# A change to a kernel

A Trainium2 kernel in Tile. Each change is traced through the code before it is run; then its result is given, and at the end why.

## The inputs

From the reference program:

~~~python
kernel_name = 'mk_cond_seq_d4_seqx_r4_36b2bd'
~~~

The reference program's inputs, by name, type and shape:

~~~text
x: float32 [64, 64, 256]
cond_256: float32 [64, 64]
L0_cond_norm_w: float32 [256, 64]
L0_cond_up_w: float32 [2048, 256]
L0_cond_down_w: float32 [256, 1024]
L1_cond_attn_gamma_w: float32 [256, 64]
L1_cond_attn_beta_w: float32 [256, 64]
L1_cond_W_q: float32 [256, 256]
L1_cond_W_k: float32 [256, 256]
L1_cond_W_v: float32 [256, 256]
L1_cond_W_o: float32 [256, 256]
L1_cond_attn_alpha_w: float32 [256, 64]
L1_cond_ffn_gamma_w: float32 [256, 64]
L1_cond_ffn_beta_w: float32 [256, 64]
L1_cond_gate_w: float32 [1024, 256]
L1_cond_hidden_w: float32 [1024, 256]
L1_cond_out_w: float32 [256, 1024]
L1_cond_out_b: float32 [256]
L1_cond_ffn_alpha_w: float32 [256, 64]
L2_cond_weight: float32 [256]
L2_cond_bias: float32 [256]
L2_cond_lin_w: float32 [256, 64]
L2_cond_lin_b: float32 [256]
L3_cond_Wd: float32 [128, 256]
L3_cond_bd: float32 [128]
L3_cond_Wu: float32 [256, 128]
L3_cond_bu: float32 [256]
L3_cond_Wdd: float32 [32768, 64]
L3_cond_bdd: float32 [32768]
L3_cond_Wdu: float32 [32768, 64]
L3_cond_bdu: float32 [32768]
~~~

## The kernel

This version passes the check below. Parts that the changes do not touch are left out, as marked.

~~~python
from contextlib import ExitStack
import concourse.bass as bass
import concourse.tile as tile
from concourse import mybir
from concourse.masks import make_identity
from concourse._compat import with_exitstack
F32 = mybir.dt.float32
F32R = mybir.dt.float32r
BF16 = mybir.dt.bfloat16
AF = mybir.ActivationFunctionType
ALU = mybir.AluOpType
AX = mybir.AxisListType
PSUM = bass.MemoryType.PSUM
DRAM = bass.MemoryType.DRAM
P = 128
NB = 64
L = 64
D = 256
NTOK = NB * L
T = 512
NBLK = NTOK // T
BB = T // L
TT = T // P
FF = 1024
# ... lines 25 to 33 stand in the diff
    i = 0
    for _ in main[0]:
        i += 1
        for k, (g, cnt) in enumerate(others):
            while done[k] < cnt * i // n:
                if next(g, None) is None:
                    done[k] = cnt
                    break
                done[k] += 1
    for g, _ in others:
        for _ in g:
            pass
@with_exitstack
def tile_kernel(ctx: ExitStack, tc, xT, x, condT, cw, upT, downT, qkvT, woT, ghT, outT_w,
                vecs, rows, g1, g2, out):
    nc = tc.nc
# ... lines 50 to 56 stand in the diff
        return ps[0].tile([P, 512], F32, tag=tag, bufs=bufs, name=f"{name}_{uid[0]}")
    x1d = dram.tile([NTOK, D], F32, name="x1d")
    x2d = dram.tile([NTOK, D], F32, name="x2d")
    alphad = dram.tile([2, NB, D], F32, name="alphad")
    s1d = dram.tile([2, NB, 128, BN], F32, name="s1d")
    s2d = dram.tile([2, NB, 64, D], F32, name="s2d")
    ident = const.tile([P, P], F32, name="ident")
    make_identity(nc, ident)
    nhalf = const.tile([P, TT], F32, name="nhalf")
    nc.gpsimd.memset(nhalf, -0.5)
    ones = const.tile([P, P], F32, name="ones")
    nc.gpsimd.memset(ones, 1.0)
    par = const.tile([P, 2], F32, name="par")
    part = const.tile([P, 1], mybir.dt.int32, name="part")
    nc.gpsimd.iota(part, pattern=[[0, 1]], base=0, channel_multiplier=1)
    pbit = const.tile([P, 1], mybir.dt.int32, name="pbit")
    nc.vector.tensor_scalar(pbit, part, 16, None, ALU.bitwise_and)
    pf = const.tile([P, 1], F32, name="pf")
    nc.vector.tensor_copy(pf, pbit)
    nc.vector.tensor_scalar(par[:, 1:2], pf, 1.0 / 16.0, None, ALU.mult)
    nc.vector.tensor_scalar(par[:, 0:1], pf, -1.0 / 16.0, 1.0, ALU.mult, ALU.add)
    ct = const.tile([64, NB], F32, name="ct")
    nc.sync.dma_start(out=ct, in_=condT)
    cwt = const.tile([64, 8, D], F32, name="cwt")
    nc.sync.dma_start(out=cwt, in_=cw)
    vc = const.tile([P, 7, 2], F32, name="vc")
    nc.scalar.dma_start(out=vc, in_=vecs)
    bo_tm = const.tile([P, D], F32, name="bo_tm")
    nc.scalar.dma_start(out=bo_tm, in_=rows[0:1, :].broadcast_to([P, D]))
    cv = const.tile([P, 8, 2, NB], F32, name="cv")
    for v in range(8):
        pb = bank("cv")
        for c in range(2):
            nc.tensor.matmul(pb[:, c * NB:(c + 1) * NB], lhsT=cwt[:, v, c * P:(c + 1) * P], rhs=ct,
                             start=True, stop=True)
        src = pb[:, 0:2 * NB].rearrange("p (c b) -> p c b", c=2)
        if v == V_NORM:
            nc.vector.tensor_scalar(cv[:, v], src, 1.0, None, ALU.add)
        elif v == V_LIN:
            th = const.tile([P, 2, NB], F32, name="th")
            for c in range(2):
                nc.scalar.activation(th[:, c], src[:, c], AF.Tanh, bias=vc[:, 3, c:c + 1])
                nc.vector.tensor_scalar(th[:, c], th[:, c], vc[:, 2, c:c + 1], vc[:, 1, c:c + 1],
                                        ALU.add, ALU.mult)
                nc.vector.tensor_scalar(cv[:, v, c], th[:, c], vc[:, 2, c:c + 1], None, ALU.add)
        else:
            nc.vector.tensor_copy(cv[:, v], src)
    w2 = const.tile([P, 2], F32, name="w2")
    nc.vector.tensor_tensor(w2, vc[:, 1, :], vc[:, 1, :], ALU.mult)
    for i, v in enumerate((V_AA, V_FA)):
        pb = bank("al")
        nc.tensor.matmul(pb[:NB, :D], lhsT=ct, rhs=cwt[:, v, :], start=True, stop=True)
        al = const.tile([NB, D], F32, name=f"al{i}")
        nc.vector.tensor_copy(al, pb[:NB, :D])
        nc.sync.dma_start(out=alphad[i], in_=al)
    gl = const.tile([66, NB], F32, name="gl")
    nc.scalar.mul(gl[0:64], ct, 0.1)
    nc.vector.memset(gl[64:66], 1.0)
    nc.vector.memset(gl[64:65], 0.1)
    stage = ctx.enter_context(tc.tile_pool(name="stage", bufs=2))
    def split_in(name, src, kc, n):
        hi = wts.tile([P, kc, n], F32R, name=f"{name}_hi")
        lo = wts.tile([P, kc, n], F32R, name=f"{name}_lo")
        step = 512 if n % 512 == 0 else 256
        v = src.rearrange("(c p) n -> p c n", p=P)
        for c in range(kc):
            for j in range(0, n, step):
                uid[0] += 1
                st = stage.tile([P, 512], F32, tag="st", name=f"st{uid[0]}")
                nc.sync.dma_start(out=st[:, :step], in_=v[:, c, j:j + step])
                nc.scalar.copy(hi[:, c, j:j + step], st[:, :step])
                nc.vector.tensor_tensor(lo[:, c, j:j + step], st[:, :step],
                                        hi[:, c, j:j + step].bitcast(F32), ALU.subtract)
        return hi, lo
    def mm3(out, l, r, first, last):
        nc.tensor.matmul(out, lhsT=l[0], rhs=r[0], start=first, stop=False)
        nc.tensor.matmul(out, lhsT=l[0], rhs=r[1], start=False, stop=False)
        nc.tensor.matmul(out, lhsT=l[1], rhs=r[0], start=False, stop=last)
    def rsqrt(pool, ss, scale, eps, name):
        ms = pool.tile([P, TT], F32, tag="ms", name=f"ms_{name}")
        nc.gpsimd.tensor_scalar(ms, ss, scale, eps, ALU.mult, ALU.add)
        rs = pool.tile([P, TT], F32, tag="rs", name=f"rs_{name}")
        nc.gpsimd.tensor_tensor(rs, ms, nhalf, ALU.pow)
        return rs
    def bc(v, c, b0):
        return cv[:, v, c, b0:b0 + BB].unsqueeze(2).broadcast_to([P, BB, L])
    def b3(ap):
        return ap.rearrange("p (b l) -> p b l", l=L)
    def gen_steps(pool):
        for which, (g, sd) in enumerate(((g1, s1d), (g2, s2d))):
            sflat = sd.rearrange("s b x y -> s b (x y)")
            W = 512
            for k in range(16384 // W):
                gt = pool.tile([66, 2, W], F32, tag="gt", bufs=2, name=f"gt{which}_{k}")
                nc.scalar.dma_start(out=gt, in_=g.rearrange("k (s r) -> k s r", s=2)[:, :, k * W:(k + 1) * W])
                stg = pool.tile([P, W], F32, tag="stg", bufs=2, name=f"stg{which}_{k}")
                for j in range(W // 512):
                    pb = bank("gen")
# ... lines 155 to 157 left out
                    if j % 2 == 0:
                        nc.scalar.copy(stg[:, j * 512:(j + 1) * 512], pb)
                    else:
                        nc.vector.tensor_copy(stg[:, j * 512:(j + 1) * 512], pb)
                    yield True
                for s in range(2):
                    nc.scalar.dma_start(out=sflat[s, :, k * W:(k + 1) * W], in_=stg[s * 64:(s + 1) * 64, :])
    def l0_steps(pool, up, wq, wm):
        blk, til = {}, {}
        def prep(i):
            t0, b0 = i * T, i * BB
            xf = pool.tile([P, 2, T], F32, tag="xf", bufs=1, name=f"xf{i}")
            nc.sync.dma_start(out=xf, in_=xT.rearrange("(c p) t -> p c t", p=P)[:, :, t0:t0 + T])
            xt = pool.tile([P, TT, D], F32, tag="xt", bufs=2, name=f"xt{i}")
            nc.sync.dma_start(out=xt, in_=x[t0:t0 + T, :].rearrange("(t p) d -> p t d", p=P))
            ss = pool.tile([P, TT], F32, tag="ss", bufs=2, name=f"ss{i}")
            for t in range(TT):
                junk = pool.tile([P, D], F32, tag="junk", bufs=1, name=f"junk{i}_{t}")
                nc.scalar.activation(junk, xt[:, t], AF.Square, accum_out=ss[:, t:t + 1])
            rs = rsqrt(pool, ss, 1.0 / D, 1e-6, f"l0_{i}")
            xh = pool.tile([P, 2, T], F32R, tag="xh", bufs=2, name=f"xh{i}")
            xl = pool.tile([P, 2, T], F32R, tag="xl", bufs=2, name=f"xl{i}")
            for c in range(2):
                xs = pool.tile([P, T], F32, tag="xs", bufs=2, name=f"xs{i}_{c}")
                nc.vector.tensor_tensor(b3(xs), b3(xf[:, c]), bc(V_NORM, c, b0), ALU.mult)
                nc.scalar.copy(xh[:, c], xs)
                nc.vector.tensor_tensor(xl[:, c], xs, xh[:, c].bitcast(F32), ALU.subtract)
            x1 = pool.tile([P, TT, D], F32, tag="x1", bufs=2, name=f"x1_{i}")
            blk[i] = (xt, rs, xh, xl, x1)
        def upper(g_, ch):
            i, t = divmod(g_, TT)
            xt, rs, xh, xl, x1 = blk[i]
            ts = slice(t * P, (t + 1) * P)
            if ch == 0:
                til[g_] = pool.tile([P, FF], F32, tag="h", bufs=2, name=f"h{g_}")
            h = til[g_]
            pg, pv = bank("pg"), bank("pv")
            for dst, off in ((pg, FF), (pv, 0)):
                o = off + ch * 512
                for c in range(2):
                    mm3(dst, (xh[:, c, ts], xl[:, c, ts]),
                        (up[0][:, c, o:o + 512], up[1][:, c, o:o + 512]), c == 0, c == 1)
            g = pool.tile([P, 512], F32, tag="g", bufs=2, name=f"g{g_}_{ch}")
            nc.scalar.activation(g, pg, AF.Gelu, scale=rs[:, t:t + 1])
            nc.vector.scalar_tensor_tensor(h[:, ch * 512:(ch + 1) * 512], pv, rs[:, t:t + 1], g,
                                           ALU.mult, ALU.mult)
        def quant(g_):
            h = til[g_]
            am = pool.tile([P, 4], F32, tag="am", bufs=4, name=f"am{g_}")
            nc.vector.tensor_reduce(am[:, 0:1], h, AX.X, ALU.max, apply_absolute_value=True)
            nc.vector.tensor_scalar(am[:, 1:2], am[:, 0:1], 1e-5, 1.0 / 127.0, ALU.max, ALU.mult)
            nc.vector.reciprocal(am[:, 2:3], am[:, 1:2])
            nc.vector.tensor_scalar(am[:, 3:4], am[:, 1:2], wm, None, ALU.mult)
            hm = pool.tile([P, FF], F32, tag="hm", bufs=1, name=f"hm{g_}")
            nc.vector.tensor_scalar(hm, h, am[:, 2:3], MAGIC, ALU.mult, ALU.add)
            q = pool.tile([P, FF], BF16, tag="q", bufs=2, name=f"q{g_}")
            nc.vector.tensor_scalar(q, hm, -MAGIC, 127.0, ALU.add, ALU.min)
            qt = pool.tile([P, 8, P], BF16, tag="qt", bufs=3, name=f"qt{g_}")
            nc.sync.dma_start_transpose(out=qt, in_=q)
            til[g_] = (am, qt)
        def lower(g_):
            i, t = divmod(g_, TT)
            xt, rs, xh, xl, x1 = blk[i]
            am, qt = til.pop(g_)
            py = bank("py")
            for f in range(8):
                nc.tensor.matmul(py[:, :D], lhsT=qt[:, f, :], rhs=wq[:, f, :], start=f == 0, stop=f == 7)
            nc.vector.scalar_tensor_tensor(x1[:, t], py[:, :D], am[:, 3:4], xt[:, t], ALU.mult, ALU.add)
            if t == TT - 1:
                t0 = i * T
                nc.sync.dma_start(out=x1d[t0:t0 + T, :].rearrange("(t p) d -> p t d", p=P), in_=x1)
                del blk[i]
        n = NBLK * TT
        prep(0)
        for g_ in range(n + 2):
            if g_ < n:
                upper(g_, 0)
                yield True
                upper(g_, 1)
                if g_ % TT == 1 and g_ // TT + 1 < NBLK:
                    prep(g_ // TT + 1)
                quant(g_)
# ... lines 240 to 246 stand in the diff
        up = split_in("up", upT, 2, 2 * FF)
        wts = keep
        wq = upw.tile([P, 8, D], BF16, name="wq")
        wd = [pool.tile([P, 4, D], F32, tag="h", bufs=2, name=f"wd{j}") for j in range(2)]
        sa = const.tile([P, 2], F32, name="sa")
        dv = downT.rearrange("(f p) d -> p f d", p=P)
        for j in range(2):
            nc.sync.dma_start(out=wd[j], in_=dv[:, 4 * j:4 * j + 4, :])
            wj = pool.tile([P, 4, D], F32, tag="hm", bufs=1, name=f"wj{j}")
            nc.scalar.activation(wj, wd[j], AF.Abs, accum_out=sa[:, j:j + 1])
        sb = const.tile([P, 4], F32, name="sb")
        nc.vector.tensor_tensor(sb[:, 0:1], sa[:, 0:1], sa[:, 1:2], ALU.add)
        pb = bank("wm")
        nc.tensor.matmul(pb[:, 0:1], lhsT=ones, rhs=sb[:, 0:1], start=True, stop=True)
        nc.vector.tensor_scalar(sb[:, 1:2], pb[:, 0:1], 1.0 / (FF * D), 1e-5, ALU.mult, ALU.max)
        nc.vector.reciprocal(sb[:, 2:3], sb[:, 1:2])
        wm = sb[:, 1:2]
        for j in range(2):
            wj = pool.tile([P, 4, D], F32, tag="hm", bufs=1, name=f"wk{j}")
            nc.vector.tensor_scalar(wj, wd[j], sb[:, 2:3], MAGIC, ALU.mult, ALU.add)
            nc.vector.tensor_scalar(wj, wj, -MAGIC, 1.0, ALU.add, ALU.min)
            nc.vector.tensor_scalar(wq[:, 4 * j:4 * j + 4, :], wj, -1.0, None, ALU.max)
        drive((l0_steps(pool, up, wq, wm), NBLK * TT * 2), (gen_steps(pool), 64))
    qkv = split_in("qkv", qkvT, 2, 3 * D)
# ... lines 271 to 278 stand in the diff
            nc.scalar.activation(junk, x1[:, t], AF.Square, accum_out=ss[:, t:t + 1])
        rs = rsqrt(pool, ss, 1.0 / D, 1e-6, f"{name}{i}")
        xn = pool.tile([P, TT, D], F32, tag="xn", bufs=1, name=f"xn{name}{i}")
        for t in range(TT):
# ... lines 283 to 443 stand in the diff
            for tp in range(TT // 2):
# ... lines 445 to 450 stand in the diff
                    nc.vector.bn_stats(st[:, t], x3[:, t])
                    nc.vector.bn_aggr(mv[:, t], st[:, t])
# ... lines 453 to 503 stand in the diff
           L1_cond_hidden_w, L1_cond_out_w, L1_cond_out_b, L1_cond_ffn_alpha_w, L2_cond_weight,
           L2_cond_bias, L2_cond_lin_w, L2_cond_lin_b, L3_cond_Wd, L3_cond_bd, L3_cond_Wu,
           L3_cond_bu, L3_cond_Wdd, L3_cond_bdd, L3_cond_Wdu, L3_cond_bdu):
    import numpy as np
    import concourse.bacc as bacc
    from concourse.bass_utils import run_bass_kernel_spmd
    def col(v):
        v = np.asarray(v)
        if v.shape[0] == P:
            return np.stack([v, v], axis=1)
        return v.reshape(2, P).T
    xa = np.asarray(x).reshape(NTOK, D)
    cws = [L0_cond_norm_w, L1_cond_attn_gamma_w, L1_cond_attn_beta_w, L1_cond_attn_alpha_w,
           L1_cond_ffn_gamma_w, L1_cond_ffn_beta_w, L1_cond_ffn_alpha_w, L2_cond_lin_w]
    wv = np.asarray(L1_cond_W_v).reshape(8, 2, 16, D).transpose(1, 0, 2, 3).reshape(D, D)
    qkvT = np.concatenate([np.asarray(L1_cond_W_q).T, np.asarray(L1_cond_W_k).T, wv.T], axis=1)
    ghT = np.concatenate([np.asarray(L1_cond_gate_w).T, np.asarray(L1_cond_hidden_w).T], axis=1)
    vecs = np.stack([col(v) for v in (L1_cond_out_b, L2_cond_weight, L2_cond_bias, L2_cond_lin_b,
                                      L3_cond_bu, L3_cond_bd, L3_cond_bu)], axis=1)
    def gmat(w, b, base, n0, n1):
        wt = np.asarray(w).reshape(n0, n1, 64).transpose(2, 1, 0).reshape(64, n0 * n1)
        bt = np.asarray(b).reshape(n0, n1).T.reshape(1, n0 * n1)
        return np.concatenate([wt, bt, np.asarray(base).T.reshape(1, n0 * n1)], axis=0)
    arrays = {
        "xT": xa.T, "x": xa, "condT": np.asarray(cond_256).T,
        "cw": np.stack([np.asarray(w).T for w in cws], axis=1),
        "upT": np.asarray(L0_cond_up_w).T, "downT": np.asarray(L0_cond_down_w).T,
        "qkvT": qkvT, "woT": np.asarray(L1_cond_W_o).T, "ghT": ghT,
        "outT_w": np.asarray(L1_cond_out_w).T, "vecs": vecs,
        "rows": np.asarray(L1_cond_out_b).reshape(1, D),
        "g1": gmat(L3_cond_Wdd, L3_cond_bdd, L3_cond_Wd, BN, D),
        "g2": gmat(L3_cond_Wdu, L3_cond_bdu, L3_cond_Wu, D, BN),
    }
    arrays = {k: np.ascontiguousarray(v) for k, v in arrays.items()}
    nc = bacc.Bacc("TRN2", target_bir_lowering=False, num_devices=1)
    args = {k: nc.dram_tensor(f"in_{k}", v.shape, mybir.dt.from_np(v.dtype), kind="ExternalInput").ap()
            for k, v in arrays.items()}
    args["out"] = nc.dram_tensor("out_y", (D, NTOK), F32, kind="ExternalOutput").ap()
    with tile.TileContext(nc) as tc:
        tile_kernel(tc, **args)
    r = run_bass_kernel_spmd(nc, [{f"in_{k}": v for k, v in arrays.items()}], core_ids=[0])
    got = r.results[0]["out_y"]
    return np.ascontiguousarray(np.asarray(got).T.reshape(NB, L, D))
~~~

## The check

Each version is built for the chip and then run in the instruction-level simulator with its race detector on. The run must end, and the outputs must be finite and agree with the reference within bounds. A version can fail by a data race, a semaphore race, a deadlock, NaN or inf, wrong values, a read of memory that it has not written, or a refusal by the build. The simulator fills memory that was never written with NaN and refuses most reads of bytes that still belong to an earlier tile. Tile gives a tile its slot at its first write; tiles of one tag take their slots in the order in which the code first writes them, while other ready work may be reordered; a deadlock over slots is found when the kernel is built. The race detector takes semaphore waits and drains, with what follows from them, as order. Queue order serves between TensorE's matmuls and transposes, except in the row-tile case below; on another engine it does not order a compute instruction's write after an earlier compute instruction's read, whatever the distance. It also counts as data races, when nothing orders them, two engines on one PSUM bank and 32-partition quadrant, reads included; two matmuls from different row tiles of one tiling mode into one bank and quadrant; and two Pool instructions in which different Q7 cores both read or both write the same 16 partitions, the cores being counted from each operand's start partition. A wait on an engine's compute instruction covers its earlier compute instructions. Most reads of SBUF or PSUM bytes last written under another tensor's name are refused, padding included.

## Change 1, to the kernel above

~~~diff
--- before.py
+++ after.py
@@ -25,9 +25,6 @@
 BN = 128
 MAGIC = 12582912.0
 V_NORM, V_AG, V_AB, V_AA, V_FG, V_FB, V_FA, V_LIN = range(8)
-def interleave(*gens):
-    runs = [list(g) for g in gens]
-    return runs
 def drive(main, *others):
     n = max(1, main[1])
     done = [0] * len(others)
@@ -50,7 +47,8 @@
     const = ctx.enter_context(tc.tile_pool(name="const", bufs=1))
     wts = ctx.enter_context(tc.tile_pool(name="wts", bufs=1))
     dram = ctx.enter_context(tc.tile_pool(name="dram", bufs=1, space=DRAM))
-    ps = [ctx.enter_context(tc.tile_pool(name="ps", bufs=8, space=PSUM))]
+    ph1 = ExitStack()
+    ps = [ph1.enter_context(tc.tile_pool(name="ps1", bufs=8, space=PSUM))]
     uid = [0]
     def bank(name="b", tag="bank", bufs=8):
         uid[0] += 1
@@ -240,7 +238,7 @@
             if g_ >= 2:
                 lower(g_ - 2)
             yield True
-    with ExitStack() as ph:
+    with ph1 as ph:
         pool = ph.enter_context(tc.tile_pool(name="p1", bufs=1))
         upw = ph.enter_context(tc.tile_pool(name="upw", bufs=1))
         keep, wts = wts, upw
@@ -271,8 +269,7 @@
     wo = split_in("wo", woT, 2, D)
     gh = split_in("gh", ghT, 2, 2 * FF)
     wout = split_in("wout", outT_w, 8, D)
-    def norm_fm(pool, x1, i, vg, vb, name):
-        b0 = i * BB
+    def norm_tm(pool, x1, i, name):
         ss = pool.tile([P, TT], F32, tag="ss", bufs=2, name=f"ss{name}{i}")
         for t in range(TT):
             junk = pool.tile([P, D], F32, tag="junk", bufs=1, name=f"junk{name}{i}_{t}")
@@ -283,161 +280,211 @@
             nc.vector.tensor_scalar(xn[:, t], x1[:, t], rs[:, t:t + 1], None, ALU.mult)
         xh = pool.tile([P, 2, T], F32R, tag="xh", bufs=2, name=f"xh{name}{i}")
         xl = pool.tile([P, 2, T], F32R, tag="xl", bufs=2, name=f"xl{name}{i}")
-        for c in range(2):
-            pt = bank("pt")
-            for t in range(TT):
-                nc.tensor.transpose(pt[:, t * P:(t + 1) * P], xn[:, t, c * P:(c + 1) * P], ident)
-            xg = pool.tile([P, T], F32, tag="xg", bufs=2, name=f"xg{name}{i}_{c}")
-            nc.vector.tensor_tensor(b3(xg), b3(pt), bc(vg, c, b0), ALU.mult)
-            nc.vector.tensor_tensor(b3(xg), b3(xg), bc(vb, c, b0), ALU.add)
-            nc.scalar.copy(xh[:, c], xg)
-            nc.vector.tensor_tensor(xl[:, c], xg, xh[:, c].bitcast(F32), ALU.subtract)
-        return xh, xl
-    def load_alpha(pool, which, i):
-        at = pool.tile([P, TT, D], F32, tag="alpha", bufs=1, name=f"alpha{which}_{i}")
+        return xn, xh, xl
+    def norm_fm(pool, xn, xh, xl, i, c, vg, vb, pt):
+        b0 = i * BB
+        for t in range(TT):
+            nc.tensor.transpose(pt[:, t * P:(t + 1) * P], xn[:, t, c * P:(c + 1) * P], ident)
+        uid[0] += 1
+        xg = pool.tile([P, T], F32, tag="xg", bufs=2, name=f"xg{uid[0]}")
+        nc.vector.tensor_tensor(b3(xg), b3(pt), bc(vg, c, b0), ALU.mult)
+        nc.vector.tensor_tensor(b3(xg), b3(xg), bc(vb, c, b0), ALU.add)
+        nc.scalar.copy(xh[:, c], xg)
+        nc.vector.tensor_tensor(xl[:, c], xg, xh[:, c].bitcast(F32), ALU.subtract)
+    def load_alpha(pool, which, i, bufs):
+        at = pool.tile([P, TT, D], F32, tag="alpha", bufs=bufs, name=f"alpha{which}_{i}")
         for h in range(2):
             src = alphad[which, i * BB:(i + 1) * BB, :].rearrange("(t h) d -> h t d", h=2)[h:h + 1]
             nc.scalar.dma_start(out=at[h * 64:(h + 1) * 64], in_=src.broadcast_to([64, TT, D]))
         return at
-    def attn_steps(pool, vxs):
-        for i in range(NBLK):
-            t0, b0 = i * T, i * BB
-            x1 = pool.tile([P, TT, D], F32, tag="x1", bufs=2, name=f"ax1_{i}")
-            nc.sync.dma_start(out=x1, in_=x1d[t0:t0 + T, :].rearrange("(t p) d -> p t d", p=P))
-            at = load_alpha(pool, 0, i)
-            xh, xl = norm_fm(pool, x1, i, V_AG, V_AB, "a")
-            yield True
-            vx = vxs[0]
+    def load_block(pool, src, i, bufs):
+        xb = pool.tile([P, TT, D], F32, tag="x1", bufs=bufs, name=f"{src.name}_{i}")
+        nc.sync.dma_start(out=xb, in_=src[i * T:(i + 1) * T, :].rearrange("(t p) d -> p t d", p=P))
+        return xb
+    def attention(pool, vx):
+        blk, units = {}, {}
+        def start(i):
+            x1 = load_block(pool, x1d, i, 3)
+            blk[i] = dict(x1=x1, n=norm_tm(pool, x1, i, "a"))
+        def norm(i, c):
+            xn, xh, xl = blk[i]["n"]
+            norm_fm(pool, xn, xh, xl, i, c, V_AG, V_AB, bank("pt", "mm", 3))
+        def val(i):
+            _, xh, xl = blk[i]["n"]
             for tp in range(TT // 2):
-                pv = bank("v")
+                pv = bank("v", "mm", 3)
                 for u in range(2):
                     t = 2 * tp + u
                     ts = slice(t * P, (t + 1) * P)
                     for c in range(2):
                         mm3(pv[:, u * D:(u + 1) * D], (xh[:, c, ts], xl[:, c, ts]),
                             (qkv[0][:, c, 2 * D:], qkv[1][:, c, 2 * D:]), c == 0, c == 1)
-                for u in range(2):
-                    t = 2 * tp + u
-                    for e in range(2):
-                        nc.scalar.copy(vx[:, t, e, :, e * 16:(e + 1) * 16],
-                                       pv[:, u * D + e * P:u * D + (e + 1) * P].rearrange("p (h d) -> p h d", d=16))
+                for e in range(2):
+                    nc.scalar.copy(
+                        vx[:, 2 * tp:2 * tp + 2, e, :, e * 16:(e + 1) * 16],
+                        pv.rearrange("p (u e h d) -> p u e h d", u=2, e=2, d=16)[:, :, e])
             vb = pool.tile([P, TT, 2, 8, 32], F32, tag="vb", bufs=2, name=f"vb{i}")
             for e in range(2):
                 for h in range(2):
                     nc.sync.dma_start(out=vb[e * 64:(e + 1) * 64, :, h], in_=vx[h * 64:(h + 1) * 64, :, e])
-            qf = pool.tile([P, 2, T], F32, tag="qf", bufs=1, name=f"qf{i}")
-            kb = pool.tile([P, 2, BB, 2, L], F32, tag="kb", bufs=2, name=f"kb{i}")
-            for m in range(2):
-                pq, pk = bank("q"), bank("k")
-                for dst, off in ((pq, 0), (pk, D)):
-                    o = slice(off + m * P, off + (m + 1) * P)
-                    for c in range(2):
-                        mm3(dst, (qkv[0][:, c, o], qkv[1][:, c, o]), (xh[:, c], xl[:, c]), c == 0, c == 1)
-                nc.vector.tensor_copy(qf[:, m], pq)
-                for e in range(2):
-                    nc.scalar.activation(kb[:, m, :, e, :], b3(pk), AF.Copy, scale=par[:, e:e + 1])
-            yield True
-            oh = pool.tile([P, 2, T], F32R, tag="oh", bufs=1, name=f"oh{i}")
-            ol = pool.tile([P, 2, T], F32R, tag="ol", bufs=1, name=f"ol{i}")
-            for tp in range(TT // 2):
-                pS = [bank("S") for _ in range(4)]
-                for u in range(2):
-                    for m in range(2):
-                        for h in range(2):
-                            b = 4 * tp + 2 * u + h
-                            for j in range(4):
-                                js = slice(32 * j, 32 * (j + 1))
-                                nc.tensor.matmul(pS[j][h * 64:(h + 1) * 64, (2 * u + m) * P:(2 * u + m + 1) * P],
-                                                 lhsT=qf[js, m, b * L:(b + 1) * L],
-                                                 rhs=kb[js, m, b].rearrange("p e l -> p (e l)"),
-                                                 start=True, stop=True, tile_position=(32 * j, 64 * h))
-                po = bank("o")
-                rz = pool.tile([P, 4, 4, 2], F32, tag="rz", bufs=2, name=f"rz{i}_{tp}")
-                for j in range(4):
-                    sv = b3(pS[j])
-                    mx = pool.tile([P, 2, 8], F32, tag="mx", bufs=3, name=f"mx{i}_{tp}_{j}")
-                    nc.vector.tensor_reduce(mx[:, 0], sv, AX.X, ALU.max)
-                    ex = pool.tile([P, 512], F32, tag="ex", bufs=2, name=f"ex{i}_{tp}_{j}")
-                    nc.vector.tensor_tensor(b3(ex), sv, mx[:, 0].unsqueeze(2).broadcast_to([P, 8, L]), ALU.subtract)
-                    pe = pool.tile([P, 512], F32, tag="pe", bufs=3, name=f"pe{i}_{tp}_{j}")
-                    nc.scalar.activation(pe, ex, AF.Exp, scale=0.25)
-                    nc.vector.tensor_reduce(mx[:, 1], b3(pe), AX.X, ALU.add)
-                    nc.vector.reciprocal(rz[:, :, j], mx[:, 1].rearrange("p (a h) -> p a h", h=2))
-                    pT = bank("pT")
-                    for a in range(4):
-                        nc.tensor.transpose(pT[:, a * P:(a + 1) * P], pe[:, a * P:(a + 1) * P], ident)
-                    pts = pool.tile([P, 512], F32, tag="pts", bufs=3, name=f"pts{i}_{tp}_{j}")
-                    nc.scalar.copy(pts, pT)
-                    for u in range(2):
-                        for m in range(2):
-                            for h in range(2):
-                                o = (2 * u + m) * P + h * 64
-                                nc.tensor.matmul(po[32 * j:32 * (j + 1), o:o + 64],
-                                                 lhsT=vb[:, 2 * tp + u, h, 4 * m + j, :], rhs=pts[:, o:o + 64],
-                                                 start=True, stop=True, tile_position=(0, 32 * j))
-                    yield True
-                rp = pool.tile([P, 32, 16], F32, tag="rp", bufs=1, name=f"rp{i}_{tp}")
-                nc.vector.tensor_copy(rp, rz.rearrange("p a j h -> p (a j h)").unsqueeze(2).broadcast_to([P, 32, 16]))
-                pr = bank("pr")
-                for a in range(4):
-                    nc.tensor.transpose(pr[:, a * P:(a + 1) * P], rp[:, 8 * a:8 * a + 8].rearrange("p h d -> p (h d)"), ident)
-                of = pool.tile([P, 512], F32, tag="of", bufs=2, name=f"of{i}_{tp}")
-                nc.scalar.copy(of, po)
-                o2 = pool.tile([P, 2, 2, P], F32, tag="o2", bufs=2, name=f"o2{i}_{tp}")
-                nc.vector.tensor_tensor(o2.rearrange("p t m q -> p (t m q)"), of, pr, ALU.mult)
-                ts = slice(tp * 2 * P, (tp + 1) * 2 * P)
-                src = o2.rearrange("p t m q -> p m t q")
-                nc.scalar.copy(oh[:, :, ts].rearrange("p m (t q) -> p m t q", t=2), src)
-                nc.vector.tensor_tensor(ol[:, :, ts].rearrange("p m (t q) -> p m t q", t=2), src,
-                                        oh[:, :, ts].bitcast(F32).rearrange("p m (t q) -> p m t q", t=2), ALU.subtract)
-            x2 = pool.tile([P, TT, D], F32, tag="x2", bufs=1, name=f"ax2_{i}")
-            for tp in range(TT // 2):
-                py = bank("wo")
-                for u in range(2):
-                    t = 2 * tp + u
-                    ts = slice(t * P, (t + 1) * P)
-                    for c in range(2):
-                        mm3(py[:, u * D:(u + 1) * D], (oh[:, c, ts], ol[:, c, ts]), (wo[0][:, c], wo[1][:, c]),
-                            c == 0, c == 1)
-                dst = x2[:, 2 * tp:2 * tp + 2]
-                nc.vector.tensor_tensor(dst, py.rearrange("p (t d) -> p t d", d=D), at[:, 2 * tp:2 * tp + 2], ALU.mult)
-                nc.vector.tensor_tensor(dst, dst, x1[:, 2 * tp:2 * tp + 2], ALU.add)
-            nc.sync.dma_start(out=x2d[t0:t0 + T, :].rearrange("(t p) d -> p t d", p=P), in_=x2)
-            yield True
-    with tc.tile_pool(name="p2", bufs=1) as pool:
-        vxs = [pool.tile([P, TT, 2, 8, 32], F32, name=f"vx{j}") for j in range(1)]
-        for v in vxs:
-            nc.gpsimd.memset(v, 0.0)
-        for _ in attn_steps(pool, vxs):
-            pass
-    def ffn_steps(pool):
-        for i in range(NBLK):
-            t0, b0 = i * T, i * BB
-            x2 = pool.tile([P, TT, D], F32, tag="x1", bufs=2, name=f"fx2_{i}")
-            nc.sync.dma_start(out=x2, in_=x2d[t0:t0 + T, :].rearrange("(t p) d -> p t d", p=P))
-            at = load_alpha(pool, 1, i)
-            xh, xl = norm_fm(pool, x2, i, V_FG, V_FB, "f")
-            yield True
-            acc = [bank("acc"), bank("acc")]
-            for f in range(8):
-                pg, pv = bank("fg"), bank("fh")
-                for dst, off in ((pg, 0), (pv, FF)):
-                    o = slice(off + f * P, off + (f + 1) * P)
-                    for c in range(2):
-                        mm3(dst, (gh[0][:, c, o], gh[1][:, c, o]), (xh[:, c], xl[:, c]), c == 0, c == 1)
-                sg = pool.tile([P, T], F32, tag="sg", bufs=2, name=f"sg{i}_{f}")
-                nc.scalar.activation(sg, pg, AF.Silu)
-                hh = pool.tile([P, T], F32, tag="hh", bufs=2, name=f"hh{i}_{f}")
-                nc.vector.tensor_tensor(hh, pv, sg, ALU.mult)
-                h_hi = pool.tile([P, T], F32R, tag="hhi", bufs=2, name=f"hhi{i}_{f}")
-                nc.scalar.copy(h_hi, hh)
-                h_lo = pool.tile([P, T], F32R, tag="hlo", bufs=2, name=f"hlo{i}_{f}")
-                nc.vector.tensor_tensor(h_lo, hh, h_hi.bitcast(F32), ALU.subtract)
-                for t in range(TT):
-                    ts = slice(t * P, (t + 1) * P)
-                    mm3(acc[t // 2][:, (t % 2) * D:(t % 2 + 1) * D], (h_hi[:, ts], h_lo[:, ts]),
-                        (wout[0][:, f], wout[1][:, f]), f == 0 and t % 2 == 0, f == 7 and t % 2 == 1)
-                yield True
+            blk[i]["vb"] = vb
+            blk[i]["qf"] = pool.tile([P, 2, T], F32, tag="qf", bufs=2, name=f"qf{i}")
+            blk[i]["kb"] = pool.tile([P, 2, BB, 2, L], F32, tag="kb", bufs=2, name=f"kb{i}")
+        def qk(i, m):
+            _, xh, xl = blk[i]["n"]
+            qf, kb = blk[i]["qf"], blk[i]["kb"]
+            pq, pk = bank("q", "mm", 3), bank("k", "mm", 3)
+            for dst, off in ((pk, D), (pq, 0)):
+                o = slice(off + m * P, off + (m + 1) * P)
+                for c in range(2):
+                    mm3(dst, (qkv[0][:, c, o], qkv[1][:, c, o]), (xh[:, c], xl[:, c]), c == 0, c == 1)
+            for e in range(2):
+                nc.scalar.activation(kb[:, m, :, e, :], b3(pk), AF.Copy, scale=par[:, e:e + 1])
+            nc.scalar.copy(qf[:, m], pq)
+        def score(n):
+            i, tp, j = n // 8, n // 4 % 2, n % 4
+            qf, kb = blk[i]["qf"], blk[i]["kb"]
+            pS = bank("S", "S", 2)
+            js = slice(32 * j, 32 * (j + 1))
+            for u in range(2):
+                for m in range(2):
+                    for h in range(2):
+                        b = 4 * tp + 2 * u + h
+                        nc.tensor.matmul(pS[h * 64:(h + 1) * 64, (2 * u + m) * P:(2 * u + m + 1) * P],
+                                         lhsT=qf[js, m, b * L:(b + 1) * L],
+                                         rhs=kb[js, m, b].rearrange("p e l -> p (e l)"),
+                                         start=True, stop=True, tile_position=(32 * j, 64 * h))
+            if j == 0:
+                blk[i]["rz"] = pool.tile([P, 4, 4, 2], F32, tag="rz", bufs=2, name=f"rz{n}")
+            rz = blk[i]["rz"]
+            sv = b3(pS)
+            mx = pool.tile([P, 2, 8], F32, tag="mx", bufs=3, name=f"mx{n}")
+            nc.vector.tensor_reduce(mx[:, 0], sv, AX.X, ALU.max)
+            ex = pool.tile([P, 512], F32, tag="ex", bufs=2, name=f"ex{n}")
+            nc.vector.tensor_tensor(b3(ex), sv, mx[:, 0].unsqueeze(2).broadcast_to([P, 8, L]), ALU.subtract)
+            pe = pool.tile([P, 512], F32, tag="pe", bufs=3, name=f"pe{n}")
+            nc.scalar.activation(pe, ex, AF.Exp, scale=0.25)
+            nc.vector.tensor_reduce(mx[:, 1], b3(pe), AX.X, ALU.add)
+            nc.vector.reciprocal(rz[:, :, j], mx[:, 1].rearrange("p (a h) -> p a h", h=2))
+            units[n] = (pe, rz)
+        def turn(n):
+            pe, rz = units[n]
+            pT = bank("pT", "pT", 2)
+            for a in range(4):
+                nc.tensor.transpose(pT[:, a * P:(a + 1) * P], pe[:, a * P:(a + 1) * P], ident)
+            pts = pool.tile([P, 512], F32, tag="pts", bufs=2, name=f"pts{n}")
+            nc.scalar.copy(pts, pT)
+            units[n] = (pts, rz)
+        def weigh(n):
+            i, tp, j = n // 8, n // 4 % 2, n % 4
+            pts, rz = units.pop(n)
+            if j == 0:
+                blk[i]["po"] = bank("o", "po", 1)
+            po, vb = blk[i]["po"], blk[i]["vb"]
+            for u in range(2):
+                for m in range(2):
+                    for h in range(2):
+                        o = (2 * u + m) * P + h * 64
+                        nc.tensor.matmul(po[32 * j:32 * (j + 1), o:o + 64],
+                                         lhsT=vb[:, 2 * tp + u, h, 4 * m + j, :], rhs=pts[:, o:o + 64],
+                                         start=True, stop=True, tile_position=(0, 32 * j))
+            if j < 3:
+                return
+            rp = pool.tile([P, 32, 16], F32, tag="rp", bufs=1, name=f"rp{n}")
+            nc.vector.tensor_copy(rp, rz.rearrange("p a j h -> p (a j h)").unsqueeze(2).broadcast_to([P, 32, 16]))
+            pr = bank("pr", "mm", 3)
+            for a in range(4):
+                nc.tensor.transpose(pr[:, a * P:(a + 1) * P], rp[:, 8 * a:8 * a + 8].rearrange("p h d -> p (h d)"), ident)
+            of = pool.tile([P, 512], F32, tag="of", bufs=1, name=f"of{n}")
+            nc.scalar.copy(of, po)
+            o2 = pool.tile([P, 2, 2, P], F32, tag="o2", bufs=1, name=f"o2{n}")
+            nc.vector.tensor_tensor(o2.rearrange("p t m q -> p (t m q)"), of, pr, ALU.mult)
+            oh = pool.tile([P, 2, 2, P], F32R, tag="oh", bufs=2, name=f"oh{n}")
+            ol = pool.tile([P, 2, 2, P], F32R, tag="ol", bufs=2, name=f"ol{n}")
+            nc.scalar.copy(oh, o2)
+            nc.vector.tensor_tensor(ol, o2, oh.bitcast(F32), ALU.subtract)
+            units[n] = (oh, ol)
+        def project(n):
+            i, tp = n // 8, n // 4 % 2
+            oh, ol = units.pop(n)
+            if tp == 0:
+                blk[i]["x2"] = pool.tile([P, TT, D], F32, tag="x2", bufs=1, name=f"ax2_{i}")
+            x1, at, x2 = blk[i]["x1"], blk[i]["at"], blk[i]["x2"]
+            py = bank("wo", "mm", 3)
+            for u in range(2):
+                for c in range(2):
+                    mm3(py[:, u * D:(u + 1) * D], (oh[:, u, c], ol[:, u, c]), (wo[0][:, c], wo[1][:, c]),
+                        c == 0, c == 1)
+            dst = x2[:, 2 * tp:2 * tp + 2]
+            nc.vector.tensor_tensor(dst, py.rearrange("p (t d) -> p t d", d=D), at[:, 2 * tp:2 * tp + 2], ALU.mult)
+            nc.vector.tensor_tensor(dst, dst, x1[:, 2 * tp:2 * tp + 2], ALU.add)
+            if tp == 1:
+                nc.sync.dma_start(out=x2d[i * T:(i + 1) * T, :].rearrange("(t p) d -> p t d", p=P), in_=x2)
+                del blk[i]
+        def ahead(i, k):
+            if i < NBLK:
+                [lambda: start(i), lambda: None, lambda: norm(i, 0), lambda: norm(i, 1), lambda: None,
+                 lambda: val(i), lambda: qk(i, 0), lambda: qk(i, 1)][k]()
+        for k in range(8):
+            ahead(0, k)
+        N = NBLK * 8
+        for n in range(N + 6):
+            if n < N:
+                score(n)
+                ahead(n // 8 + 1, n % 8)
+                if n % 8 == 5:
+                    blk[n // 8]["at"] = load_alpha(pool, 0, n // 8, 1)
+            if 0 <= n - 2 < N:
+                turn(n - 2)
+            if 0 <= n - 3 < N:
+                weigh(n - 3)
+            if 0 <= n - 5 < N and (n - 5) % 4 == 3:
+                project(n - 5)
+    with ExitStack() as ph:
+        pool = ph.enter_context(tc.tile_pool(name="p2", bufs=1))
+        ps[0] = ph.enter_context(tc.tile_pool(name="ps2", bufs=1, space=PSUM))
+        vx = pool.tile([P, TT, 2, 8, 32], F32, name="vx")
+        nc.gpsimd.memset(vx, 0.0)
+        attention(pool, vx)
+    def feed_forward(pool):
+        blk, units = {}, {}
+        def start(i):
+            x2 = load_block(pool, x2d, i, 2)
+            at = load_alpha(pool, 1, i, 2)
+            blk[i] = dict(x2=x2, at=at, n=norm_tm(pool, x2, i, "f"))
+        def norm(i, c):
+            xn, xh, xl = blk[i]["n"]
+            norm_fm(pool, xn, xh, xl, i, c, V_FG, V_FB, bank("pt", "mm", 2))
+        def inner(n):
+            i, f = divmod(n, 8)
+            _, xh, xl = blk[i]["n"]
+            pg, pv = bank("fg", "gh", 4), bank("fh", "gh", 4)
+            for dst, off in ((pg, 0), (pv, FF)):
+                o = slice(off + f * P, off + (f + 1) * P)
+                for c in range(2):
+                    mm3(dst, (gh[0][:, c, o], gh[1][:, c, o]), (xh[:, c], xl[:, c]), c == 0, c == 1)
+            sg = pool.tile([P, T], F32, tag="sg", bufs=2, name=f"sg{n}")
+            nc.scalar.activation(sg, pg, AF.Silu)
+            hh = pool.tile([P, T], F32, tag="hh", bufs=2, name=f"hh{n}")
+            nc.vector.tensor_tensor(hh, pv, sg, ALU.mult)
+            h_hi = pool.tile([P, T], F32R, tag="hhi", bufs=2, name=f"hhi{n}")
+            nc.scalar.copy(h_hi, hh)
+            h_lo = pool.tile([P, T], F32R, tag="hlo", bufs=2, name=f"hlo{n}")
+            nc.vector.tensor_tensor(h_lo, hh, h_hi.bitcast(F32), ALU.subtract)
+            units[n] = (h_hi, h_lo)
+        def outer(n):
+            i, f = divmod(n, 8)
+            h_hi, h_lo = units.pop(n)
+            if f == 0:
+                blk[i]["acc"] = [bank("acc", "acc", 2) for _ in range(2)]
+            acc = blk[i]["acc"]
+            for t in range(TT):
+                ts = slice(t * P, (t + 1) * P)
+                mm3(acc[t // 2][:, (t % 2) * D:(t % 2 + 1) * D], (h_hi[:, ts], h_lo[:, ts]),
+                    (wout[0][:, f], wout[1][:, f]), f == 0 and t % 2 == 0, f == 7 and t % 2 == 1)
+            if f < 7:
+                return
+            x2, at = blk[i]["x2"], blk[i]["at"]
             x3 = pool.tile([P, TT, D], F32, tag="x3", bufs=1, name=f"x3_{i}")
             st = pool.tile([P, TT, 6], F32, tag="bst", bufs=2, name=f"bst{i}")
             mv = pool.tile([P, TT, 2], F32, tag="bmv", bufs=2, name=f"bmv{i}")
@@ -445,6 +492,8 @@
                 dst = x3[:, 2 * tp:2 * tp + 2]
                 nc.vector.tensor_tensor(dst, acc[tp].rearrange("p (t d) -> p t d", d=D),
                                         bo_tm.unsqueeze(1).broadcast_to([P, 2, D]), ALU.add)
+            for tp in range(TT // 2):
+                dst = x3[:, 2 * tp:2 * tp + 2]
                 nc.vector.tensor_tensor(dst, dst, at[:, 2 * tp:2 * tp + 2], ALU.mult)
                 nc.vector.tensor_tensor(dst, dst, x2[:, 2 * tp:2 * tp + 2], ALU.add)
                 for t in (2 * tp, 2 * tp + 1):
@@ -453,51 +502,79 @@
             rs = rsqrt(pool, mv[:, :, 1], 1.0, 1e-5, f"ln{i}")
             for t in range(TT):
                 nc.vector.tensor_scalar(x3[:, t], x3[:, t], mv[:, t, 0:1], rs[:, t:t + 1], ALU.subtract, ALU.mult)
-            x4 = pool.tile([P, 2, T], F32, tag="x4", bufs=1, name=f"x4_{i}")
-            for c in range(2):
-                pt = bank("pt3")
-                for t in range(TT):
-                    nc.tensor.transpose(pt[:, t * P:(t + 1) * P], x3[:, t, c * P:(c + 1) * P], ident)
-                nc.vector.scalar_tensor_tensor(b3(x4[:, c]), b3(pt), w2[:, c:c + 1], bc(V_LIN, c, b0),
-                                               ALU.mult, ALU.add)
-            yield True
-            pd = bank("down")
-            pu = [bank("up"), bank("up")]
             wds, wus = [], []
             for k in range(2):
-                bs = slice(b0 + 4 * k, b0 + 4 * k + 4)
-                wd_t = pool.tile([P, 4, 2, BN], F32, tag="wd", bufs=2, name=f"wd{i}_{k}")
+                bs = slice(i * BB + 4 * k, i * BB + 4 * k + 4)
+                wd_t = pool.tile([P, 4, 2, BN], F32, tag="wd", bufs=3, name=f"wd{i}_{k}")
                 for c in range(2):
                     nc.sync.dma_start(out=wd_t[:, :, c, :], in_=s1d[c, bs].rearrange("b d n -> d b n"))
-                wu_t = pool.tile([P, 4, D], F32, tag="wu", bufs=2, name=f"wu{i}_{k}")
+                wu_t = pool.tile([P, 4, D], F32, tag="wu", bufs=3, name=f"wu{i}_{k}")
                 for s in range(2):
                     nc.scalar.dma_start(out=wu_t[s * 64:(s + 1) * 64], in_=s2d[s, bs].rearrange("b n d -> n b d"))
                 wds.append(wd_t)
                 wus.append(wu_t)
-            for b in range(BB):
-                bl = slice(b * L, (b + 1) * L)
-                for c in range(2):
-                    for s in range(2):
-                        nc.tensor.matmul(pd[s * 64:(s + 1) * 64, bl],
-                                         lhsT=wds[b // 4][:, b % 4, c, s * 64:(s + 1) * 64], rhs=x4[:, c, bl],
-                                         start=c == 0, stop=c == 1, tile_position=(0, 64 * s))
-            dn = pool.tile([P, T], F32, tag="dn", bufs=1, name=f"dn{i}")
-            nc.scalar.activation(dn, pd, AF.Relu, bias=vc[:, 5, 0:1])
-            for b in range(BB):
-                bl = slice(b * L, (b + 1) * L)
-                for c in range(2):
+            blk[i] = dict(x3=x3, wds=wds, wus=wus)
+        def late(i, k):
+            if not 0 <= i < NBLK:
+                return
+            B = blk[i]
+            if k == 2:
+                B["x4"] = x4 = pool.tile([P, 2, T], F32, tag="x4", bufs=1, name=f"x4_{i}")
+            if k in (2, 3):
+                c = k - 2
+                pt = bank("pt3", "mm", 2)
+                for t in range(TT):
+                    nc.tensor.transpose(pt[:, t * P:(t + 1) * P], B["x3"][:, t, c * P:(c + 1) * P], ident)
+                nc.vector.scalar_tensor_tensor(b3(B["x4"][:, c]), b3(pt), w2[:, c:c + 1], bc(V_LIN, c, i * BB),
+                                               ALU.mult, ALU.add)
+            if k == 5:
+                pd = bank("down", "mm", 2)
+                for b in range(BB):
+                    bl = slice(b * L, (b + 1) * L)
+                    for c in range(2):
+                        for s in range(2):
+                            nc.tensor.matmul(pd[s * 64:(s + 1) * 64, bl],
+                                             lhsT=B["wds"][b // 4][:, b % 4, c, s * 64:(s + 1) * 64],
+                                             rhs=B["x4"][:, c, bl],
+                                             start=c == 0, stop=c == 1, tile_position=(0, 64 * s))
+                B["dn"] = dn = pool.tile([P, T], F32, tag="dn", bufs=1, name=f"dn{i}")
+                nc.scalar.activation(dn, pd, AF.Relu, bias=vc[:, 5, 0:1])
+                B["yo"] = pool.tile([P, 2, T], F32, tag="yo", bufs=1, name=f"yo{i}")
+            if k in (6, 7):
+                c = k - 6
+                pu = bank("up", "mm", 2)
+                for b in range(BB):
+                    bl = slice(b * L, (b + 1) * L)
                     for s in range(2):
                         o = c * P + s * 64
-                        nc.tensor.matmul(pu[c][s * 64:(s + 1) * 64, bl], lhsT=wus[b // 4][:, b % 4, o:o + 64],
-                                         rhs=dn[:, bl], start=True, stop=True, tile_position=(0, 64 * s))
-            yo = pool.tile([P, 2, T], F32, tag="yo", bufs=1, name=f"yo{i}")
-            for c in range(2):
-                nc.vector.scalar_tensor_tensor(yo[:, c], pu[c], vc[:, 4, c:c + 1], x4[:, c], ALU.add, ALU.add)
-            nc.sync.dma_start(out=out.rearrange("(c p) t -> p c t", p=P)[:, :, t0:t0 + T], in_=yo)
-            yield True
-    with tc.tile_pool(name="p3", bufs=1) as pool:
-        for _ in ffn_steps(pool):
-            pass
+                        nc.tensor.matmul(pu[s * 64:(s + 1) * 64, bl], lhsT=B["wus"][b // 4][:, b % 4, o:o + 64],
+                                         rhs=B["dn"][:, bl], start=True, stop=True, tile_position=(0, 64 * s))
+                nc.vector.scalar_tensor_tensor(B["yo"][:, c], pu, vc[:, 4, c:c + 1], B["x4"][:, c], ALU.add, ALU.add)
+                if c == 1:
+                    nc.sync.dma_start(out=out.rearrange("(c p) t -> p c t", p=P)[:, :, i * T:(i + 1) * T], in_=B["yo"])
+                    del blk[i]
+        start(0)
+        norm(0, 0)
+        norm(0, 1)
+        N = NBLK * 8
+        for n in range(N + 9):
+            i, f = divmod(n, 8)
+            if n < N:
+                inner(n)
+            if 0 <= n - 1 < N:
+                outer(n - 1)
+            if i + 1 < NBLK:
+                if f == 2:
+                    start(i + 1)
+                if f == 4:
+                    norm(i + 1, 0)
+                if f == 5:
+                    norm(i + 1, 1)
+            late(i - 1, f)
+    with ExitStack() as ph:
+        pool = ph.enter_context(tc.tile_pool(name="p3", bufs=1))
+        ps[0] = ph.enter_context(tc.tile_pool(name="ps3", bufs=1, space=PSUM))
+        feed_forward(pool)
 def kernel(x, cond_256, L0_cond_norm_w, L0_cond_up_w, L0_cond_down_w, L1_cond_attn_gamma_w,
            L1_cond_attn_beta_w, L1_cond_W_q, L1_cond_W_k, L1_cond_W_v, L1_cond_W_o,
            L1_cond_attn_alpha_w, L1_cond_ffn_gamma_w, L1_cond_ffn_beta_w, L1_cond_gate_w,
~~~

### Trace

1. The diff, in its order.
   - `interleave` is removed. The printed code never calls it.
   - PSUM pool: `ps` now comes from `ph1` (pool `ps1`, tag `bank`, 8 banks), and the first phase runs under `with ph1 as ph`.
   - `norm_fm` is split into `norm_tm` (statistics, `xn`) and a per-chunk `norm_fm`. `load_alpha` gains `bufs`; `load_block` is new.
   - `attn_steps` becomes `attention`, a software pipeline with PSUM tags `mm` 3, `S` 2, `pT` 2, `po` 1.
   - `ffn_steps` becomes `feed_forward`, with PSUM tags `mm` 2, `gh` 4, `acc` 2, plus a `late` stage one block behind.
   - Pools `p2`/`ps2` and `p3`/`ps3` are opened in their own stacks.

2. PSUM totals. Every tile is [P, 512] F32, 2048 bytes, one bank. `ps1` holds 8 banks until the first phase ends. `ps2` holds 3+2+2+1 = 8; `ps3` holds 2+4+2 = 8. The Trainium skill's PSUM page gives eight 2 KiB banks per partition, so each phase just fits, and `ph1` exits before `ps2` is entered. Does any code between the phases call `bank`? The `split_in` calls use only `stage` and `wts`. None does.

3. SBUF in `p2` is close to the limit, so in bytes (small tiles at 32).
   - const: 512+512 (`ident`, `ones`), `ct` 256, `cwt` 8192, `bo_tm` 1024, `cv` 4096, `th` 512, two `al` 2048, `gl` 256, smalls about 320: 17728.
   - weights: `qkv` 12288, `wo` 4096, `gh` 32768, `wout` 16384: 65536. `stage`: 4096.
   - `p2`: `x1` 12288, `junk` 1024, `xn` 4096, `xh`+`xl` 16384, `xg` 4096, `alpha` 4096, `vb` 16384, `qf` 8192, `kb` 16384, `ex` 4096, `pe` 6144, `pts` 4096, `rp`+`of`+`o2` 6144, `oh`+`ol` 8192, `x2` 4096, `vx` 8192, smalls about 576: 124480.
   The sum is 211840. The SBUF page leaves 224 − 16, about 208 KiB. It fits by about 1,000 bytes, tight but inside. `p3` is about 97 KiB and needs no sum.

4. Attention, are keys present when used? The preamble runs `ahead(0, 0..7)`, so `blk[0]` has `n`, `vb`, `qf`, `kb`. At n=0 `score(0)` makes `rz` and `units[0]`, and `ahead(1,0)` runs `start(1)`. n=2 runs `turn(0)`; n=3 `weigh(0)` creates `po`. n=6 runs `weigh(3)`, which sets `units[3] = (oh, ol)`; n=8 runs `project(3)`. `at` is loaded at n=5. With N=64, the last `weigh(63)` is at 66 and `project(63)` at 68; `range(70)` reaches both. Block i is deleted at n=8i+12, after `weigh(8i+7)` at 8i+10. All keys hold.

5. Can a tag deadlock because a later first write needs a slot still read by later code?
   - `x1` (3): `start(i+1)` at 8i; block i−1 is last read at `project`, 8i+4. Three are live, three slots.
   - `alpha` (1): loaded at 8i+5, after that project at 8i+4. `x2` (1): first write at 8i+8, previous store at 8i+4.
   - `qf`, `kb` (2): block i+1 written at 8i+6, block i−1 last scored at 8i−1. `vb` (2): written at 8i+5, block i−1 last weighed at 8i+2.
   - `pe` (3): at step n, pe(n) takes the slot of pe(n−3), turned at n−1. `pts` (2): pts(n−2) takes that of pts(n−4), weighed at n−1.
   - `rz` (2): group g+2 at 4g+8, group g finished at 4g+6. `oh`/`ol`: written 4g+6, read 4g+8.
   - `po` (1): `of` reads it at 4g+6, the next group writes at 4g+7.
   - `xn` (1): rewritten at 8i for block i+1; block i's transposes finished at 8(i−1)+3.
   - `mm` (3): at most `pq` and `pk` open together, each drained inside its function.
   Every reader precedes the next taker in code, so no cycle forms.

6. Row tiles: `score` uses `tile_position=(32 * j, 64 * h)`. Could two row tiles meet in one bank? Each n has its own `pS` and one j; the two h go to partitions 0–63 and 64–127. A slot returns two units later with another j, but its release depends on the VectorE reduce and subtract of `pS`, which themselves waited on the earlier matmuls. That chain supplies order beyond the queue. `weigh` uses row 0 with K=128 for every j, a single row tile, in disjoint 32-partition quadrants of `po`. The first reader, `of`, comes after j=3. The race closes.

7. Shapes in the value copy: `pv` viewed as `p u e h d` = 2·2·8·16 = 512; `[:, :, e]` leaves [P,2,8,16], and `vx[:, 2tp:2tp+2, e, :, 16e:16e+16]` is also [P,2,8,16]. The zeros in the other half come from the memset of `vx` before `attention`. `vx` is one tile, rewritten for block i+1 after the DMA reads of block i, a dependence Tile tracks. `oh[:, u, c]` matches the (2u+m)·128 column layout of `po`; `pr` uses the same a=2u+m order. Values agree.

8. Accumulation bits: `acc` starts only at `f == 0 and t % 2 == 0`. By the PSUM page a first matmul clears the bits over the whole bank and its quadrants, so t odd finds clear bits at f=0 and overwrites. `project`, `val` and `late` run column groups to completion within a bank × quadrant before the next start there. In `down`, s=0 and s=1 interleave but sit in different quadrants.

9. Feed-forward rotation. `start(0)` and both norms precede the loop. At n=8i+8 `inner` reads `blk[i+1]`, created at 8i+2 with norms at 8i+4, 8i+5; `outer(8i+7)` then replaces `blk[i]` by `x3`, `wds`, `wus`, before `late(i, 0)` looks it up. `late(i,2..7)` runs at 8i+10..8i+15 and deletes it. `x3`, `x4`, `dn`, `yo` at one buffer are next written at least a block later. `x1` and `alpha` (2): block i+1 loads at 8i+2, block i−1 was last read at 8i. `wd`, `wu` (3): two per block, the next pair at 8i+16, after the `up` matmuls. `acc` (2): next first write at 8i+9, after both bias adds at 8i+8. `h_hi`/`h_lo` (2): slot of n−2, read at step n−1. Last: n=72 gives i=9, and `late(8, 0)` returns.

10. Engines and memory: `kb` and `qf` leave PSUM on ScalarE; VectorE takes one PSUM tensor per instruction; GpSimd touches only `ms`, `rs`, `nhalf` and `vx`. Two items rest on the builder: `src.name` on a DRAM tile, and closing `ps1` while the later-opened SBUF `stage` stays open. `name="x1d"` is given at creation, and the two pools lie in different memories; nothing printed contradicts either.

11. Weighing: no fault was met. The riskiest new access is the `S` bank reused by another row tile, closed by the VectorE reads that release each `pS`; next are the thin SBUF margin and the builder items of step 10. The forecast is a pass.

Verdict before the run: it passes the check (chance of passing: 82 in 100).

### Result

The version passed the check.

## Why change 1 passed

A near version deadlocked:

~~~text
DeadlockException: Deadlock detected!
Tile x1d_66_2_3421 (needed by I-3422, InstDMACopy from kernel.py::302) is waiting for a slot of tag 'x1' of pool 'p2' (bufs=2); all of that tag's slots are held by x1d_66_0_2934, x1d_66_1_3068.
Tile alpha0_2_3423 (needed by I-3424, InstDMACopy from kernel.py::298) is waiting for a slot of tag 'alpha' of pool 'p2' (bufs=2); all of that tag's slots are held by alpha0_0_2936, alpha0_1_3070.
Tile rp11_3776 (needed by I-3777, InstTensorCopy from kernel.py::395) is waiting for a slot of tag 'rp' of pool 'p2' (bufs=1); all of that tag's slots are held by rp7_3551.
[cut]
~~~

From that version to this one:

~~~diff
--- before.py
+++ after.py
@@ -292,12 +292,12 @@
         nc.scalar.copy(xh[:, c], xg)
         nc.vector.tensor_tensor(xl[:, c], xg, xh[:, c].bitcast(F32), ALU.subtract)
-    def load_alpha(pool, which, i):
-        at = pool.tile([P, TT, D], F32, tag="alpha", bufs=2, name=f"alpha{which}_{i}")
+    def load_alpha(pool, which, i, bufs):
+        at = pool.tile([P, TT, D], F32, tag="alpha", bufs=bufs, name=f"alpha{which}_{i}")
         for h in range(2):
             src = alphad[which, i * BB:(i + 1) * BB, :].rearrange("(t h) d -> h t d", h=2)[h:h + 1]
             nc.scalar.dma_start(out=at[h * 64:(h + 1) * 64], in_=src.broadcast_to([64, TT, D]))
         return at
-    def load_block(pool, src, i):
-        xb = pool.tile([P, TT, D], F32, tag="x1", bufs=2, name=f"{src.name}_{i}")
+    def load_block(pool, src, i, bufs):
+        xb = pool.tile([P, TT, D], F32, tag="x1", bufs=bufs, name=f"{src.name}_{i}")
         nc.sync.dma_start(out=xb, in_=src[i * T:(i + 1) * T, :].rearrange("(t p) d -> p t d", p=P))
         return xb
@@ -305,7 +305,6 @@
         blk, units = {}, {}
         def start(i):
-            x1 = load_block(pool, x1d, i)
-            at = load_alpha(pool, 0, i)
-            blk[i] = dict(x1=x1, at=at, n=norm_tm(pool, x1, i, "a"))
+            x1 = load_block(pool, x1d, i, 3)
+            blk[i] = dict(x1=x1, n=norm_tm(pool, x1, i, "a"))
         def norm(i, c):
             xn, xh, xl = blk[i]["n"]
@@ -434,4 +433,6 @@
                 score(n)
                 ahead(n // 8 + 1, n % 8)
+                if n % 8 == 5:
+                    blk[n // 8]["at"] = load_alpha(pool, 0, n // 8, 1)
             if 0 <= n - 2 < N:
                 turn(n - 2)
@@ -449,6 +450,6 @@
         blk, units = {}, {}
         def start(i):
-            x2 = load_block(pool, x2d, i)
-            at = load_alpha(pool, 1, i)
+            x2 = load_block(pool, x2d, i, 2)
+            at = load_alpha(pool, 1, i, 2)
             blk[i] = dict(x2=x2, at=at, n=norm_tm(pool, x2, i, "f"))
         def norm(i, c):
~~~

The weak place is slot rotation in `attention`. `start(i + 1)` runs at n = 8i, yet block i−1's `x1` and `at` are last read by `project(8i-1)` at n = 8i+4.

In the near version both tags had 2 buffers and were loaded in `start`. The message shows block 2's `x1` and `alpha` waiting while blocks 0 and 1 hold every slot. The likely cycle: `norm(2, 0)` at n = 10 takes an `mm` bank for `pt`, and its transposes need `xn`, hence the blocked load. `pr` of `weigh(7)` and `py` of `project(7)` take `mm` banks later in code, so they wait behind it, and `project(7)` would release block 0. The waiting `rp11`, held off by `rp7`, fits: `rp7` is read by those `pr` transposes. The cut message does not print the `mm` link.

Here `load_block(pool, x1d, i, 3)` gives blocks i−1, i and i+1 a slot each. `load_alpha(pool, 0, n // 8, 1)` runs at n = 8i+5, after that `project`, so one buffer serves. The deciding rule, from the check's statement: tiles of one tag are first written in code order, so a release must not depend on a later taker that needs the slot it frees.

On a chip. No chip run of this version is shown, and a pass in the simulator leaves that open.

The trace in hindsight. Step 5 decided it: "Three are live, three slots" for `x1`, and `alpha` loaded at 8i+5 after the project at 8i+4; its rotation counts recount correctly. Step 3's SBUF sum with `p2` open, 211840 bytes, recounts too, about 1,000 below about 212,800.

Step 3 is false in "`p3` is about 97 KiB": the pool sums to 97664 bytes, about 95.4 KiB. Step 10 is false in "GpSimd touches only `ms`, `rs`, `nhalf` and `vx`": among others, it also writes `ones` and `part`, and reads `ss` and `mv`, all in SBUF.

Step 10 left `src.name` and the closing of `ps1` under an open `stage` to the builder; the pass settles both for the build, and the `p2` fit.

To carry over. When a Tile loop is turned into a software pipeline, compare, for each tag, the step of the new first write with the step of the last read of the tile it replaces, and follow whether that last read itself needs a slot, such as a shared PSUM tag, taken later in code.
